# A change to a kernel

A Trainium2 kernel in raw Bass for eight cores. Each change is traced through the code before it is run; then its result is given, and at the end why.

## The inputs

From the reference program:

~~~python
kernel_name = 'mk_macaron_d1_jaxref_1024_57b0de'
~~~

The reference program's inputs, by name, type and shape, before any split over the cores:

~~~text
L0_attn_x: float32 [16, 2048, 1024]
L0_attn_mix_k: float32 [1, 1, 1024]
L0_attn_mix_v: float32 [1, 1, 1024]
L0_attn_mix_r: float32 [1, 1, 1024]
L0_attn_Wk: float32 [1024, 1024]
L0_attn_Wv: float32 [1024, 1024]
L0_attn_Wr: float32 [1024, 1024]
L0_attn_Wo: float32 [1024, 1024]
L0_attn_time_decay: float32 [16]
L0_attn_time_first: float32 [16]
L0_ffn_W_r: float32 [1024, 1024]
L0_ffn_W_k: float32 [1024, 1024]
L0_ffn_W_v: float32 [1024, 1024]
L0_ffn_mu_r: float32 [1024]
L0_ffn_mu_k: float32 [1024]
~~~

## The kernel

This version passes the check below.

~~~python
import contextlib
import numpy as np
import ml_dtypes
import concourse.bass as bass
import concourse.mybir as mybir
from concourse.bass_utils import run_bass_kernel_spmd
F32 = mybir.dt.float32
BF16 = mybir.dt.bfloat16
AF = mybir.ActivationFunctionType
ALU = mybir.AluOpType
NCORES = 8
SEQ = 2048
C = 1024
H = 16
ROWS = 2 * SEQ
BLK = 512
NBLK = SEQ // BLK
NPH = 6 * NBLK
WNAMES = ["fwkt", "fwrt", "fwvt", "wkt", "wvt", "wrt", "wot"]
MNAMES = ["mukt", "murt", "mxkt", "mxvt", "mxrt"]
RING = 6
LEAD = 16
PET = 3
def seq_of(p):
    return p % 2
def is_attn(p):
    return p % 6 in (2, 3)
def block_of(p):
    return p // 6
def ffn_no(p):
    return sum(not is_attn(q) for q in range(p))
def attn_no(p):
    return sum(is_attn(q) for q in range(p))
def n_mix(p):
    return 3 if is_attn(p) else 2
def mix_no(p):
    return sum(n_mix(q) for q in range(p))
def n_fill(p):
    return 32 if is_attn(p) else 24
def fill_no(p):
    return sum(n_fill(q) for q in range(p))
def n_early(p):
    return 2 if p < NPH and not is_attn(p - 1) else 0
def vr_fill():
    order = ["r0", "r1"]
    for j in range(8):
        order.append(f"v{j}")
        if j < 6:
            order.append(f"r{j + 2}")
    return order
VR = vr_fill()
def from_load(p):
    return p % 6 < 2
def _build_nc():
    nc = bass.Bass("TRN2", target_bir_lowering=False)
    x_d = nc.dram_tensor("x", [ROWS, C], F32, kind="ExternalInput").ap()
    out_d = nc.dram_tensor("out", [ROWS, C], F32, kind="ExternalOutput").ap()
    w_d = {n: nc.dram_tensor(n, [128, 8 * C], F32, kind="ExternalInput").ap()
           for n in WNAMES}
    idf_d = nc.dram_tensor("idf", [128, 128], BF16, kind="ExternalInput").ap()
    two_d = nc.dram_tensor("two", [128, 128], F32, kind="ExternalInput").ap()
    sml_d = nc.dram_tensor("sml", [128, 43], F32, kind="ExternalInput").ap()
    es = contextlib.ExitStack()
    sb = lambda name, shape, dt: es.enter_context(nc.sbuf_tensor(name, shape, dt))
    ps = lambda name, shape, dt: es.enter_context(nc.psum_tensor(name, shape, dt))
    sem = lambda name: es.enter_context(nc.semaphore(name))
    w_sb = {n: sb(n + "_s", [128, 8 * C], BF16) for n in WNAMES}
    w3 = {n: w_sb[n][:].rearrange("p (cc d) -> p cc d", cc=8) for n in WNAMES}
    R = [sb(f"R{s}", [128, 4 * C], F32) for s in range(2)]
    X = [sb(f"X{k}", [128, 8 * BLK], BF16) for k in range(3)]
    zfm = [sb(f"zfm{s}", [128, 8 * (LEAD + BLK)], BF16) for s in range(2)]
    z3 = [zfm[s][:].rearrange("p (cc t) -> p cc t", cc=8) for s in range(2)]
    ztm = [sb(f"ztm{k}", [128, C], BF16) for k in range(2)]
    E = sb("E", [128, 8 * BLK], F32)
    Eb = E[:].bitcast(BF16)
    S = sb("S", [128, BLK + 1], F32)
    two = sb("two_s", [128, 128], F32)
    sml = sb("sml_s", [128, 43], F32)
    small = sb("small", [128, 125], F32)
    omu = small[:, 0:40]
    dec = small[:, 40:43]
    st = [small[:, 43 + 12 * k:55 + 12 * k] for k in range(4)]
    mv = [small[:, 91 + 2 * k:93 + 2 * k] for k in range(4)]
    rn = [small[:, 99 + 2 * k:101 + 2 * k] for k in range(4)]
    scar = [small[:, 107 + 9 * s:116 + 9 * s] for s in range(2)]
    idb = w_sb["wot"][:, 0:128]
    G = [ps(f"G{k}", [128, 2 * BLK], F32) for k in range(RING // 2)]
    Tp = ps("Tp", [128, C], BF16)
    D = ps("D", [128, BLK], F32)
    ew = dec[:, 1:2]
    eu = dec[:, 2:3]
    def mu_ap(p, m, cc):
        k = 8 * (2 + m if is_attn(p) else m) + cc
        return sml[:, k:k + 1]
    def omu_ap(p, m, cc):
        k = 8 * (2 + m if is_attn(p) else m) + cc
        return omu[:, k:k + 1]
    def ek(j):
        return E[:, BLK * j:BLK * (j + 1)]
    def gj(j):
        return Eb[:, 2 * BLK * j:2 * BLK * j + BLK]
    def ka(j):
        return Eb[:, BLK * j:BLK * (j + 1)]
    def th(t):
        o = 4 * BLK + C * (t % 2)
        return E[:, o:o + C]
    def bank(f):
        o = BLK * (f % 2)
        return G[(f % RING) // 2][:, o:o + BLK]
    def banks(f):
        return G[(f % RING) // 2][:]
    def rtile(p, t):
        return R[seq_of(p)][:, C * t:C * (t + 1)]
    def slot_no(p, m):
        return (mix_no(p) + m + attn_no(p)) % 3
    def xslot(p, m):
        return X[slot_no(p, m)][:].rearrange("p (cc t) -> p cc t", cc=8)
    def gate(p, j):
        o = BLK * (j % 3)
        return X[slot_no(p, 0)][:].bitcast(F32)[:, o:o + BLK]
    def rden_of(p):
        return X[slot_no(p, 0)][:].bitcast(F32)[:, 3 * BLK:4 * BLK]
    def vbank(p, j):
        return bank(fill_no(p) + 8 + VR.index(f"v{j}"))
    def rbank(p, j):
        return bank(fill_no(p) + 8 + VR.index(f"r{j}"))
    sW = {n: [sem(f"w_{n}{k}") for k in range(8)] for n in WNAMES}
    sC = sem("consts")
    sLoad = [[sem(f"load{s}{t}") for t in range(4)] for s in range(2)]
    sStore = [[sem(f"store{s}{t}") for t in range(4)] for s in range(2)]
    sPro = sem("prologue_v")
    sDec = sem("decay")
    sT = sem("z_transposed")
    sTd = [sem("z_transposed_even"), sem("z_transposed_odd")]
    sK = sem("k_chunk")
    sR = sem("ffn_r_tile")
    sV = sem("ffn_v_tile")
    sAv = sem("attn_v_chunk")
    sAr = sem("attn_r_chunk")
    sDm = sem("den_matmul")
    sO = sem("attn_o_tile")
    aK = sem("k_evicted")
    aTf = sem("ffn_tanh")
    aTa = sem("attn_tanh")
    aD = sem("den_reciprocal")
    aN = sem("z_normed")
    aEv = sem("z_evicted")
    aZ = sem("z_before")
    aM = sem("mu_z")
    vKa = sem("ka_squared")
    vU = sem("ffn_gated")
    vR = sem("residual")
    vB = sem("bn_stats")
    vS = sem("mean_var")
    vX = sem("mixed")
    vE = sem("ek_sum")
    vDs = sem("den_steps")
    vEv = sem("ekv")
    vSc = sem("scanned")
    vNu = sem("num")
    vG = sem("g")
    gP = sem("rstd_steps")
    gR = sem("rstd")
    gOne = sem("tanh_and_one")
    gQ = sem("gate_over_den")
    def emptied():
        out = []
        for p in range(NPH):
            fi, ai = ffn_no(p), attn_no(p)
            out += [(aK, 8 * p + j + 1) for j in range(8)]
            if is_attn(p):
                for name in VR:
                    j = int(name[1])
                    out.append((vG if name[0] == "v" else aTa, 8 * ai + j + 1))
                for t in range(4):
                    out += [(vR, 4 * p + t + 1)] * 2
            else:
                for t in range(4):
                    out += [(aTf, 4 * fi + t + 1)] * 2
                    out += [(vU, 4 * fi + t + 1)] * 2
        return out
    EMPTIED = emptied()
    def used():
        out, last = {}, {}
        for p in range(NPH):
            fi, ai = ffn_no(p), attn_no(p)
            if is_attn(p):
                by = [(vG, 8 * ai + 8), (sAv, 8 * ai + 8), (sAr, 8 * ai + 8)]
            else:
                by = [(sK, 8 * p + 8), (sR, 4 * fi + 4)]
            for m in range(n_mix(p)):
                out[p, m] = last.get(slot_no(p, m))
                last[slot_no(p, m)] = by[m]
        return out
    USED = used()
    def tensor_program(t_):
        def bank_free(f):
            if f >= RING:
                t_.wait_ge(*EMPTIED[f - RING])
        def transposes(p, t):
            n = 4 * p + t
            t_.wait_ge(aN, n + 1)
            if n > 0:
                t_.wait_ge(aEv, n)
            z = ztm[n % 2]
            last = None
            for cc in range(8):
                last = t_.transpose(Tp[:, cc * 128:(cc + 1) * 128],
                                    z[:, cc * 128:(cc + 1) * 128], idb)
            last.then_inc(sT, 1)
        def weight_ready(p, name, k):
            if p in (0, 2):
                t_.wait_ge(sW[name][k], 16)
        def chunk(p, m, name, j, f):
            x = xslot(p, m)
            bank_free(f)
            weight_ready(p, name, j)
            last = None
            for cc in range(8):
                if j == 0:
                    t_.wait_ge(vX, 8 * (mix_no(p) + m) + cc + 1)
                last = t_.matmul(bank(f), w3[name][:, j, 128 * cc:128 * (cc + 1)],
                                 x[:, cc, :], start=cc == 0, stop=cc == 7)
            return last
        def token_tile(p, t, f, lhs, name):
            bank_free(f)
            bank_free(f + 1)
            last = None
            for cc in range(8):
                if t == 0:
                    weight_ready(p, name, cc)
                a = lhs(cc)
                t_.matmul(bank(f), a, w3[name][:, cc, 0:512],
                          start=cc == 0, stop=cc == 7)
                last = t_.matmul(bank(f + 1), a, w3[name][:, cc, 512:1024],
                                 start=cc == 0, stop=cc == 7)
            return last
        def k_stage(p, name):
            f0 = fill_no(p)
            for j in range(8):
                chunk(p, 0, name, j, f0 + j).then_inc(sK, 1)
                if j % 2 == 1 and 0 < p < PET - 1:
                    transposes(p + 1, j // 2)
        def ffn(p):
            f0, fi = fill_no(p) + 8, ffn_no(p)
            k_stage(p, "fwkt")
            t_.wait_ge(vX, 8 * (mix_no(p) + 2))
            x = xslot(p, 1)
            for t in range(4):
                c = slice(128 * t, 128 * (t + 1))
                token_tile(p, t, f0 + 4 * t, lambda cc: x[:, cc, c],
                           "fwrt").then_inc(sR, 1)
                if t == 0:
                    if p == 0:
                        for u in range(4):
                            transposes(1, u)
                    t_.wait_ge(vKa, 8 * fi + 8)
                token_tile(p, t, f0 + 4 * t + 2, lambda cc: ka(cc)[:, c],
                           "fwvt").then_inc(sV, 1)
        def attn(p):
            f0, ai = fill_no(p) + 8, attn_no(p)
            def o_pair(f, t, cc):
                a = gj(cc)[:, 128 * t:128 * (t + 1)]
                t_.matmul(bank(f), a, w3["wot"][:, cc, 0:512],
                          start=cc == 0, stop=cc == 7)
                return t_.matmul(bank(f + 1), a, w3["wot"][:, cc, 512:1024],
                                 start=cc == 0, stop=cc == 7)
            k_stage(p, "wkt")
            for i, name in enumerate(VR):
                j = int(name[1])
                if name[0] == "v":
                    chunk(p, 1, "wvt", j, f0 + i).then_inc(sAv, 1)
                else:
                    chunk(p, 2, "wrt", j, f0 + i).then_inc(sAr, 1)
                if i == 0:
                    t_.wait_ge(vE, 7 * (ai + 1))
                    if ai > 0:
                        t_.wait_ge(vDs, 3 * ai)
                    t_.matmul(D[:], two[:], S[:, 0:BLK], start=True,
                              stop=True).then_inc(sDm, 1)
            for ccs in (range(0, 6), range(6, 8)):
                for t in range(2):
                    f = f0 + 16 + 2 * t
                    if ccs[0] == 0:
                        bank_free(f)
                        bank_free(f + 1)
                    for cc in ccs:
                        weight_ready(p, "wot", cc)
                        t_.wait_ge(vG, 8 * ai + cc + 1)
                        last = o_pair(f, t, cc)
                    if ccs[-1] == 7:
                        last.then_inc(sO, 1)
            for t in range(2, 4):
                f = f0 + 16 + 2 * t
                bank_free(f)
                bank_free(f + 1)
                for cc in range(8):
                    last = o_pair(f, t, cc)
                last.then_inc(sO, 1)
        t_.wait_ge(sC, 16 * 3)
        for t in range(4):
            transposes(0, t)
        for p in range(NPH):
            if is_attn(p):
                attn(p)
            else:
                ffn(p)
    def vector_program(v):
        v.wait_ge(sC, 16 * 3)
        v.tensor_scalar(omu, sml[:, 0:40], -1.0, 1.0, ALU.mult, ALU.add)
        for s in range(2):
            v.memset(z3[s][:, :, 0:LEAD], 0.0)
        v.memset(small[:, 107:125], 0.0)
        v.drain().then_inc(sPro, 1)
        def stats(p, t):
            if p >= NPH:
                return
            n = 4 * p + t
            if from_load(p):
                v.wait_ge(sLoad[seq_of(p)][t], 16 * (block_of(p) + 1))
            else:
                v.wait_ge(vR, 4 * (p - 2) + t + 1)
            r = rtile(p, t)
            if n >= 4:
                v.wait_ge(vS, n - 3)
                v.wait_ge(gR, n - 3)
            v.bn_stats(st[n % 4][:, 0:6], r[:, 0:512])
            v.bn_stats(st[n % 4][:, 6:12], r[:, 512:1024]).then_inc(vB, 1)
            v.wait_ge(vB, n + 1)
            v.bn_aggr(mv[n % 4], st[n % 4]).then_inc(vS, 1)
        def mix(p, m, cc):
            if p >= NPH:
                return
            k = 8 * (mix_no(p) + m) + cc
            v.wait_ge(aM, k + 1)
            x = xslot(p, m)[:, cc, :]
            v.scalar_tensor_tensor(x, z3[seq_of(p)][:, cc,
                                                    LEAD - 1:LEAD + BLK - 1],
                                   omu_ap(p, m, cc), x, ALU.mult,
                                   ALU.add).then_inc(vX, 1)
        def late_mixes(p):
            return p > 0 and is_attn(p - 1)
        def ffn(p):
            fi, q, nx = ffn_no(p), p + 1, p + 2
            f0 = fill_no(p) + 8
            for j in range(8):
                v.wait_ge(aK, 8 * p + j + 1)
                v.tensor_mul(ka(j), ka(j), ka(j)).then_inc(vKa, 1)
                if p == 0 and j < 4:
                    stats(1, j)
                if late_mixes(p) and j < 4:
                    mix(p, 1, 4 + j)
                if j == 4 and from_load(q) and q > 1 and q < NPH:
                    stats(q, 3)
            for cc in range(8):
                mix(q, 0, cc)
            for t in range(4):
                v.wait_ge(sV, 4 * fi + t + 1)
                v.wait_ge(aTf, 4 * fi + t + 1)
                v.scalar_tensor_tensor(th(t), th(t), 1.0,
                                       banks(f0 + 4 * t + 2), ALU.add,
                                       ALU.mult).then_inc(vU, 1)
                mix(q, 1, 2 * t)
                v.wait_ge(vU, 4 * fi + t + 1)
                v.scalar_tensor_tensor(rtile(p, t), th(t), 0.25, rtile(p, t),
                                       ALU.mult, ALU.add).then_inc(vR, 1)
                mix(q, 1, 2 * t + 1)
                if not from_load(nx):
                    stats(nx, t)
                elif t > 0:
                    stats(nx, t - 1)
            if from_load(nx):
                pass
        def attn(p):
            ai, q, nx, s = attn_no(p), p + 1, p + 2, seq_of(p)
            f0 = fill_no(p) + 8
            es_ = S[:, 0:BLK]
            sx = S[:, 0:BLK]
            sy = S[:, 1:BLK + 1]
            ewb = ew.broadcast_to([128, BLK])
            rden = rden_of(p)
            for j in range(8):
                v.wait_ge(aK, 8 * p + j + 1)
                if j == 1:
                    if ai > 0:
                        v.wait_ge(vNu, 8 * ai)
                    v.tensor_add(es_, ek(0), ek(1)).then_inc(vE, 1)
                if j > 1:
                    v.wait_ge(vE, 7 * ai + j - 1)
                    v.tensor_add(es_, es_, ek(j)).then_inc(vE, 1)
                mix(p, 2, j)
                if late_mixes(p) and j < 4:
                    mix(p, 1, 4 + j)
            cb = scar[s][:, 8:9]
            v.wait_ge(sDm, ai + 1)
            v.tensor_copy(S[:, 0:1], cb)
            v.tensor_tensor_scan(sy, ewb, D[:], cb, ALU.mult,
                                 ALU.add).then_inc(vDs, 1)
            if ai > 0:
                v.wait_ge(gQ, 8 * ai)
            v.tensor_scalar(rden, D[:], eu, 2e-6, ALU.mult,
                            ALU.max).then_inc(vDs, 1)
            v.wait_ge(vDs, 3 * ai + 2)
            v.tensor_copy(cb, S[:, BLK:BLK + 1])
            v.tensor_add(rden, rden, sx).then_inc(vDs, 1)
            def gated(j):
                v.wait_ge(gQ, 8 * ai + j + 1)
                v.wait_ge(vNu, 8 * ai + j + 1)
                v.tensor_mul(gj(j), vbank(p, j), gate(p, j)).then_inc(vG, 1)
            def ekv(j):
                v.wait_ge(sAv, 8 * ai + j + 1)
                v.tensor_mul(vbank(p, j), ek(j), vbank(p, j)).then_inc(vEv, 1)
            ekv(0)
            for j in range(8):
                n = vbank(p, j)
                if j > 0:
                    v.wait_ge(vNu, 8 * ai + j)
                else:
                    v.wait_ge(vDs, 3 * ai + 3)
                cj = scar[s][:, j:j + 1]
                v.tensor_copy(S[:, 0:1], cj)
                if j > 0:
                    gated(j - 1)
                v.wait_ge(vEv, 8 * ai + j + 1)
                v.tensor_tensor_scan(sy, ewb, n, cj, ALU.mult,
                                     ALU.add).then_inc(vSc, 1)
                if j < 7:
                    ekv(j + 1)
                v.wait_ge(vSc, 8 * ai + j + 1)
                v.tensor_copy(cj, S[:, BLK:BLK + 1])
                v.scalar_tensor_tensor(n, n, eu, sx, ALU.mult,
                                       ALU.add).then_inc(vNu, 1)
            gated(7)
            mix(q, 0, 0)
            mix(q, 0, 1)
            for t in range(4):
                v.wait_ge(sO, 4 * ai + t + 1)
                v.tensor_add(rtile(p, t), rtile(p, t),
                             banks(f0 + 16 + 2 * t)).then_inc(vR, 1)
                if t < 3:
                    mix(q, 0, 2 * t + 2)
                    mix(q, 0, 2 * t + 3)
                if t > 0:
                    stats(nx, t - 1)
            stats(nx, 3)
            for cc in range(4):
                mix(q, 1, cc)
        for t in range(4):
            stats(0, t)
        for m in range(2):
            for cc in range(8):
                mix(0, m, cc)
        for p in range(NPH):
            if is_attn(p):
                attn(p)
            else:
                ffn(p)
    def scalar_program(s_):
        s_.wait_ge(sC, 16 * 3)
        s_.activation(dec[:, 0:1], sml[:, 40:41], AF.Exp)
        s_.activation(dec[:, 2:3], sml[:, 41:42], AF.Exp)
        s_.drain()
        s_.activation(dec[:, 1:2], dec[:, 0:1], AF.Exp, scale=-1.0)
        s_.drain().then_inc(sDec, 1)
        s_.wait_ge(sPro, 1)
        def tile_transposed(n):
            if n < 4 * PET:
                s_.wait_ge(sT, n + 1)
            else:
                s_.wait_ge(sTd[n % 2], 16 * ((n - 4 * PET) // 2 + 1))
        def norm(p, t):
            if p >= NPH:
                return
            n = 4 * p + t
            s_.wait_ge(gR, n + 1)
            if n >= 2:
                tile_transposed(n - 2)
            s_.activation(ztm[n % 2][:], rtile(p, t), AF.Identity,
                          bias=rn[n % 4][:, 1:2],
                          scale=rn[n % 4][:, 0:1]).then_inc(aN, 1)
        def evict_z(p, t):
            n = 4 * p + t
            if t == 0 and p >= 2:
                s_.wait_ge(vX, 8 * mix_no(p - 1))
                s_.wait_ge(aM, 8 * mix_no(p - 1))
                s_.wait_ge(aZ, 2 * p - 2)
            tile_transposed(n)
            s_.copy(z3[seq_of(p)][:, :,
                                  LEAD + 128 * t:LEAD + 128 * (t + 1)],
                    Tp[:].rearrange("p (cc t) -> p cc t",
                                    cc=8)).then_inc(aEv, 1)
        def column_before(p):
            if p >= NPH:
                return
            z = z3[seq_of(p)]
            k = (p % 6) // 2
            if p >= 2:
                s_.wait_ge(vX, 8 * mix_no(p - 1))
                s_.wait_ge(aZ, 2 * p - 2)
            s_.copy(z[:, :, LEAD - 1:LEAD], z[:, :, k:k + 1]).then_inc(aZ, 1)
        def column_kept(p):
            z = z3[seq_of(p)]
            k = (p % 6) // 2
            if p < PET:
                s_.wait_ge(aEv, 4 * p + 4)
            else:
                tile_transposed(4 * p + 2)
                tile_transposed(4 * p + 3)
            s_.wait_ge(aZ, 2 * p + 1)
            s_.copy(z[:, :, k:k + 1],
                    z[:, :, LEAD + BLK - 1:LEAD + BLK]).then_inc(aZ, 1)
        def mu_z(p, m, cc):
            if p >= NPH:
                return
            k = mix_no(p) + m
            if cc == 0:
                if m == 0:
                    column_kept(p)
                if USED[p, m]:
                    s_.wait_ge(*USED[p, m])
            s_.activation(xslot(p, m)[:, cc, :],
                          z3[seq_of(p)][:, cc, LEAD:LEAD + BLK], AF.Identity,
                          scale=mu_ap(p, m, cc)).then_inc(aM, 1)
        def after_relu(p, j):
            q = p + 1
            if q < PET:
                if j == 1:
                    evict_z(q, 0)
                    norm(q, 2)
                elif j == 3:
                    evict_z(q, 1)
                elif j == 5:
                    evict_z(q, 2)
                elif j == 6:
                    norm(q, 3)
                    column_before(q)
                elif j == 7:
                    evict_z(q, 3)
            elif j == 1:
                norm(q, 2)
            elif j == 4:
                norm(q, 3)
            elif j == 7:
                column_before(q)
        def ffn(p):
            fi, q, nx = ffn_no(p), p + 1, p + 2
            f0 = fill_no(p)
            for j in range(8):
                s_.wait_ge(sK, 8 * p + j + 1)
                s_.activation(ka(j), bank(f0 + j), AF.Relu).then_inc(aK, 1)
                if p > 0:
                    after_relu(p, j)
            if p == 0:
                column_before(1)
                norm(1, 0)
                norm(1, 1)
                evict_z(1, 0)
                norm(1, 2)
                evict_z(1, 1)
                norm(1, 3)
                evict_z(1, 2)
                evict_z(1, 3)
            for cc in range(8):
                mu_z(q, 0, cc)
            for t in range(4):
                s_.wait_ge(sR, 4 * fi + t + 1)
                if t >= 2:
                    s_.wait_ge(vR, 4 * p + t - 1)
                elif p > 0:
                    s_.wait_ge(vR, 4 * p)
                s_.activation(th(t), banks(f0 + 8 + 4 * t), AF.Tanh,
                              scale=0.5).then_inc(aTf, 1)
                if t < 2:
                    for cc in range(4):
                        mu_z(q, 1, 4 * t + cc)
                elif t - 2 < n_early(nx):
                    norm(nx, t - 2)
        def attn(p):
            ai, q, nx = attn_no(p), p + 1, p + 2
            f0 = fill_no(p)
            rden = rden_of(p)
            mu_z(p, 2, 0)
            for j in range(8):
                s_.wait_ge(sK, 8 * p + j + 1)
                if j == 4:
                    s_.wait_ge(vR, 4 * p)
                s_.activation(ek(j), bank(f0 + j), AF.Exp).then_inc(aK, 1)
                if j < 7:
                    mu_z(p, 2, j + 1)
            for j in range(8):
                s_.wait_ge(sAr, 8 * ai + j + 1)
                if j >= 3:
                    s_.wait_ge(vG, 8 * ai + j - 2)
                s_.activation(gate(p, j), rbank(p, j), AF.Tanh,
                              scale=0.5).then_inc(aTa, 1)
                if j == 1:
                    s_.wait_ge(vDs, 3 * ai + 3)
                    s_.activation(rden, rden, AF.Ln).then_inc(aD, 1)
                    s_.wait_ge(aD, 2 * ai + 1)
                    s_.activation(rden, rden, AF.Exp,
                                  scale=-1.0).then_inc(aD, 1)
                elif j >= 2 and j < 6:
                    norm(q, j - 2)
                elif j == 6:
                    column_before(q)
            for cc in range(8):
                mu_z(q, 0, cc)
            for cc in range(4):
                mu_z(q, 1, cc)
            for t in range(n_early(nx)):
                norm(nx, t)
            for cc in range(4, 8):
                mu_z(q, 1, cc)
        column_before(0)
        norm(0, 0)
        norm(0, 1)
        evict_z(0, 0)
        norm(0, 2)
        evict_z(0, 1)
        norm(0, 3)
        evict_z(0, 2)
        evict_z(0, 3)
        for m in range(2):
            for cc in range(8):
                mu_z(0, m, cc)
        for p in range(NPH):
            if is_attn(p):
                attn(p)
            else:
                ffn(p)
    def gpsimd_program(g):
        def weight(nm, first, behind):
            for k in range(first, behind):
                c = slice(C * k, C * (k + 1))
                g.dma_start(w_sb[nm][:, c], w_d[nm][:, c]).then_inc(sW[nm][k], 16)
        def rstd(p, t):
            if p >= NPH:
                return
            n = 4 * p + t
            r, m = rn[n % 4], mv[n % 4]
            g.wait_ge(vS, n + 1)
            if n >= 4:
                g.wait_ge(aN, n - 3)
            g.tensor_scalar(r[:, 1:2], m[:, 1:2], 1.0, 1e-5, ALU.mult,
                            ALU.add).then_inc(gP, 1)
            g.wait_ge(gP, 2 * n + 1)
            g.tensor_tensor(r[:, 0:1], r[:, 1:2], sml[:, 42:43],
                            ALU.pow).then_inc(gP, 1)
            g.wait_ge(gP, 2 * n + 2)
            g.tensor_scalar(r[:, 1:2], m[:, 0:1], -1.0, r[:, 0:1], ALU.mult,
                            ALU.mult).then_inc(gR, 1)
        g.wait_ge(sLoad[0][0], 16)
        weight("fwkt", 0, 8)
        g.wait_ge(sC, 16 * 3)
        for t in range(4):
            rstd(0, t)
        weight("fwrt", 0, 8)
        weight("fwvt", 0, 8)
        for t in range(4):
            rstd(1, t)
        for nm in WNAMES[3:6]:
            weight(nm, 0, 8)
        for p in range(NPH):
            if is_attn(p):
                ai = attn_no(p)
                rden = rden_of(p)
                for j in range(8):
                    g.wait_ge(aTa, 8 * ai + j + 1)
                    g.tensor_scalar(gate(p, j), gate(p, j), 1.0, None,
                                    ALU.add).then_inc(gOne, 1)
                    if j == 0:
                        g.wait_ge(aD, 2 * (ai + 1))
                    g.wait_ge(gOne, 8 * ai + j + 1)
                    g.tensor_mul(gate(p, j), gate(p, j),
                                 rden).then_inc(gQ, 1)
            if p == 1:
                g.wait_ge(sT, 4 * PET)
                weight("wot", 0, 8)
            for t in range(4):
                rstd(p + 2, t)
    def sync_program(y):
        def rows(p, t):
            o = SEQ * seq_of(p) + BLK * block_of(p) + 128 * t
            return slice(o, o + 128)
        y.dma_start(sml[:], sml_d).then_inc(sC, 16)
        y.dma_start(idb, idf_d).then_inc(sC, 16)
        y.dma_start(two[:], two_d).then_inc(sC, 16)
        for p in range(2):
            if p == 1:
                y.wait_ge(sW["fwkt"][5], 16)
            for t in range(4):
                y.dma_start(rtile(p, t),
                            x_d[rows(p, t), :]).then_inc(sLoad[p][t], 16)
        def transposed(p, t):
            if p < PET or p >= NPH:
                return
            n = 4 * p + t
            if t == 0:
                y.wait_ge(vX, 8 * mix_no(p - 1))
                y.wait_ge(aM, 8 * mix_no(p - 1))
                y.wait_ge(aZ, 2 * p - 2)
            y.wait_ge(aN, n + 1)
            y.dma_start_transpose(
                z3[seq_of(p)][:, :, LEAD + 128 * t:LEAD + 128 * (t + 1)],
                ztm[n % 2][:]).then_inc(sTd[n % 2], 16)
        def stored(p, t):
            s, b = seq_of(p), block_of(p)
            y.wait_ge(vR, 4 * p + t + 1)
            y.dma_start(out_d[rows(p, t), :],
                        rtile(p, t)).then_inc(sStore[s][t], 16)
            if b + 1 < NBLK:
                y.wait_ge(sStore[s][t], 16 * (b + 1))
                y.dma_start(rtile(p, t),
                            x_d[rows(p + 2, t), :]).then_inc(sLoad[s][t], 16)
        for p in range(NPH):
            for t in range(n_early(p + 1), 4):
                transposed(p + 1, t)
            if p % 6 < 4:
                for t in range(n_early(p + 2)):
                    transposed(p + 2, t)
            else:
                stored(p, 0)
                stored(p, 1)
                transposed(p + 2, 0)
                stored(p, 2)
                transposed(p + 2, 1)
                stored(p, 3)
        for s in range(2):
            for t in range(4):
                y.wait_ge(sStore[s][t], 16 * NBLK)
        y.nop()
    with nc.Block() as block:
        @block.tensor
        def _(tensor):
            tensor_program(tensor)
        @block.vector
        def _(vector):
            vector_program(vector)
        @block.scalar
        def _(scalar):
            scalar_program(scalar)
        @block.sync
        def _(sync):
            sync_program(sync)
        @block.gpsimd
        def _(gpsimd):
            gpsimd_program(gpsimd)
    es.close()
    return nc
def kernel(L0_attn_x, L0_attn_mix_k, L0_attn_mix_v, L0_attn_mix_r,
           L0_attn_Wk, L0_attn_Wv, L0_attn_Wr, L0_attn_Wo,
           L0_attn_time_decay, L0_attn_time_first,
           L0_ffn_W_r, L0_ffn_W_k, L0_ffn_W_v, L0_ffn_mu_r, L0_ffn_mu_k):
    f32 = np.float32
    x = np.ascontiguousarray(np.asarray(L0_attn_x, dtype=f32))
    def rows_by_chunk(w):
        a = np.asarray(w, dtype=f32).T.reshape(8, 128, C)
        return np.ascontiguousarray(a.transpose(1, 0, 2).reshape(128, 8 * C))
    def cols_by_chunk(w):
        a = np.asarray(w, dtype=f32).T.reshape(8, 128, 8, 128)
        return np.ascontiguousarray(a.transpose(1, 2, 0, 3).reshape(128, 8 * C))
    def by_head(w):
        a = np.asarray(w, dtype=f32).reshape(128, 8, C).transpose(1, 0, 2)
        return cols_by_chunk(a.reshape(C, C))
    def rows_by_head(w):
        return np.ascontiguousarray(
            np.asarray(w, dtype=f32).T.reshape(128, 8 * C))
    weights = {
        "fwkt": cols_by_chunk(L0_ffn_W_k), "fwrt": rows_by_chunk(L0_ffn_W_r),
        "fwvt": rows_by_chunk(L0_ffn_W_v), "wkt": by_head(L0_attn_Wk),
        "wvt": by_head(L0_attn_Wv), "wrt": by_head(L0_attn_Wr),
        "wot": rows_by_head(L0_attn_Wo),
    }
    def mutile(v):
        return np.asarray(v, dtype=f32).reshape(8, 128).T
    def per_partition(v):
        return np.repeat(np.asarray(v, dtype=f32).reshape(H), 128 // H)[:, None]
    sml = np.ascontiguousarray(np.concatenate(
        [mutile(L0_ffn_mu_k), mutile(L0_ffn_mu_r), mutile(L0_attn_mix_k),
         mutile(L0_attn_mix_v), mutile(L0_attn_mix_r),
         per_partition(L0_attn_time_decay), per_partition(L0_attn_time_first),
         np.full((128, 1), -0.5, f32)], axis=1))
    head = np.arange(128) // (128 // H)
    consts = {
        "idf": np.eye(128, dtype=f32).astype(ml_dtypes.bfloat16),
        "two": np.where(head[:, None] == head[None, :], f32(2), f32(0)),
        "sml": sml,
    }
    nc = _build_nc()
    in_maps = []
    for c in range(NCORES):
        m = {"x": np.ascontiguousarray(x[2 * c:2 * c + 2].reshape(ROWS, C))}
        m.update(weights)
        m.update(consts)
        in_maps.append(m)
    res = run_bass_kernel_spmd(nc, in_maps, core_ids=list(range(NCORES)))
    out = np.stack([np.asarray(r["out"], dtype=f32) for r in res.results])
    return out.reshape(16, 2048, 1024)
~~~

## The check

Each version is built for the chip and then run in the instruction-level simulator with its race detector on. The run must end, and the outputs must be finite and agree with the reference within bounds. A version can fail by a data race, a semaphore race, a deadlock, NaN or inf, wrong values, a read of memory that it has not written, or a refusal by the build. The simulator fills memory that was never written with NaN and refuses most reads of bytes that still belong to an earlier tile. The race detector takes semaphore waits and drains, with what follows from them, as order. Queue order serves between TensorE's matmuls and transposes, except in the row-tile case below; on another engine it does not order a compute instruction's write after an earlier compute instruction's read, whatever the distance. It also counts as data races, when nothing orders them, two engines on one PSUM bank and 32-partition quadrant, reads included; two matmuls from different row tiles of one tiling mode into one bank and quadrant; and two Pool instructions in which different Q7 cores both read or both write the same 16 partitions, the cores being counted from each operand's start partition. A wait on an engine's compute instruction covers its earlier compute instructions. Most reads of SBUF or PSUM bytes last written under another tensor's name are refused, padding included.

## Change 1, to the kernel above

~~~diff
--- before.py
+++ after.py
@@ -35,20 +35,34 @@
     return 3 if is_attn(p) else 2
 def mix_no(p):
     return sum(n_mix(q) for q in range(p))
+def mix_count(p, m, cc):
+    n = 8 * (mix_no(p) + m) + cc + 1
+    if is_attn(p) and is_attn(p - 1):
+        if m == 1 and cc >= 4:
+            n += cc - 3
+        elif m == 2 and cc < 4:
+            n += cc - 4
+    return n
 def n_fill(p):
-    return 32 if is_attn(p) else 24
+    return 30 if is_attn(p) else 24
 def fill_no(p):
     return sum(n_fill(q) for q in range(p))
 def n_early(p):
-    return 2 if p < NPH and not is_attn(p - 1) else 0
+    if p >= NPH or is_attn(p - 1):
+        return 0
+    return 1 if from_load(p) else 2
 def vr_fill():
-    order = ["r0", "r1"]
-    for j in range(8):
-        order.append(f"v{j}")
-        if j < 6:
-            order.append(f"r{j + 2}")
+    order = ["v0", "r0"]
+    for j in range(1, 8):
+        order += [f"r{j}", f"v{j}"]
     return order
 VR = vr_fill()
+def by_sums(p):
+    return p % 6 in (4, 5)
+def stat_no(p):
+    return 4 * sum(not by_sums(q) for q in range(p))
+def sum_no(p):
+    return 4 * sum(by_sums(q) for q in range(p))
 def from_load(p):
     return p % 6 < 2
 def _build_nc():
@@ -81,12 +95,14 @@
     dec = small[:, 40:43]
     st = [small[:, 43 + 12 * k:55 + 12 * k] for k in range(4)]
     mv = [small[:, 91 + 2 * k:93 + 2 * k] for k in range(4)]
+    sm = [small[:, 43 + 12 * k:46 + 12 * k] for k in range(4)]
     rn = [small[:, 99 + 2 * k:101 + 2 * k] for k in range(4)]
     scar = [small[:, 107 + 9 * s:116 + 9 * s] for s in range(2)]
     idb = w_sb["wot"][:, 0:128]
     G = [ps(f"G{k}", [128, 2 * BLK], F32) for k in range(RING // 2)]
-    Tp = ps("Tp", [128, C], BF16)
-    D = ps("D", [128, BLK], F32)
+    TD = ps("TD", [128, 2 * BLK], F32)
+    Tp = TD[:, 0:BLK].bitcast(BF16)
+    D = TD[:, BLK:2 * BLK]
     ew = dec[:, 1:2]
     eu = dec[:, 2:3]
     def mu_ap(p, m, cc):
@@ -109,6 +125,8 @@
         return G[(f % RING) // 2][:, o:o + BLK]
     def banks(f):
         return G[(f % RING) // 2][:]
+    def obanks(p, t):
+        return TD[:] if t == 0 else banks(fill_no(p) + 22 + 2 * t)
     def rtile(p, t):
         return R[seq_of(p)][:, C * t:C * (t + 1)]
     def slot_no(p, m):
@@ -146,6 +164,7 @@
     aN = sem("z_normed")
     aEv = sem("z_evicted")
     aZ = sem("z_before")
+    aSq = sem("squares_summed")
     aM = sem("mu_z")
     vKa = sem("ka_squared")
     vU = sem("ffn_gated")
@@ -160,6 +179,7 @@
     vNu = sem("num")
     vG = sem("g")
     gP = sem("rstd_steps")
+    gMn = sem("minus_mean")
     gR = sem("rstd")
     gOne = sem("tanh_and_one")
     gQ = sem("gate_over_den")
@@ -172,7 +192,7 @@
                 for name in VR:
                     j = int(name[1])
                     out.append((vG if name[0] == "v" else aTa, 8 * ai + j + 1))
-                for t in range(4):
+                for t in range(1, 4):
                     out += [(vR, 4 * p + t + 1)] * 2
             else:
                 for t in range(4):
@@ -218,7 +238,7 @@
             last = None
             for cc in range(8):
                 if j == 0:
-                    t_.wait_ge(vX, 8 * (mix_no(p) + m) + cc + 1)
+                    t_.wait_ge(vX, mix_count(p, m, cc))
                 last = t_.matmul(bank(f), w3[name][:, j, 128 * cc:128 * (cc + 1)],
                                  x[:, cc, :], start=cc == 0, stop=cc == 7)
             return last
@@ -259,12 +279,21 @@
                            "fwvt").then_inc(sV, 1)
         def attn(p):
             f0, ai = fill_no(p) + 8, attn_no(p)
-            def o_pair(f, t, cc):
+            def o_pair(t, cc):
                 a = gj(cc)[:, 128 * t:128 * (t + 1)]
-                t_.matmul(bank(f), a, w3["wot"][:, cc, 0:512],
+                o = obanks(p, t)
+                t_.matmul(o[:, 0:512], a, w3["wot"][:, cc, 0:512],
                           start=cc == 0, stop=cc == 7)
-                return t_.matmul(bank(f + 1), a, w3["wot"][:, cc, 512:1024],
+                return t_.matmul(o[:, 512:1024], a,
+                                 w3["wot"][:, cc, 512:1024],
                                  start=cc == 0, stop=cc == 7)
+            def o_banks_free(t):
+                if t == 0:
+                    t_.wait_ge(vDs, 3 * ai + 3)
+                    t_.wait_ge(aEv, 4 * PET)
+                else:
+                    bank_free(f0 + 14 + 2 * t)
+                    bank_free(f0 + 15 + 2 * t)
             k_stage(p, "wkt")
             for i, name in enumerate(VR):
                 j = int(name[1])
@@ -275,28 +304,24 @@
                 if i == 0:
                     t_.wait_ge(vE, 7 * (ai + 1))
                     if ai > 0:
-                        t_.wait_ge(vDs, 3 * ai)
+                        t_.wait_ge(vR, 4 * (p - 1 if is_attn(p - 1)
+                                            else p - 5) + 1)
                     t_.matmul(D[:], two[:], S[:, 0:BLK], start=True,
                               stop=True).then_inc(sDm, 1)
             for ccs in (range(0, 6), range(6, 8)):
-                for t in range(2):
-                    f = f0 + 16 + 2 * t
+                for t in range(3):
                     if ccs[0] == 0:
-                        bank_free(f)
-                        bank_free(f + 1)
+                        o_banks_free(t)
                     for cc in ccs:
                         weight_ready(p, "wot", cc)
                         t_.wait_ge(vG, 8 * ai + cc + 1)
-                        last = o_pair(f, t, cc)
+                        last = o_pair(t, cc)
                     if ccs[-1] == 7:
                         last.then_inc(sO, 1)
-            for t in range(2, 4):
-                f = f0 + 16 + 2 * t
-                bank_free(f)
-                bank_free(f + 1)
-                for cc in range(8):
-                    last = o_pair(f, t, cc)
-                last.then_inc(sO, 1)
+            o_banks_free(3)
+            for cc in range(8):
+                last = o_pair(3, cc)
+            last.then_inc(sO, 1)
         t_.wait_ge(sC, 16 * 3)
         for t in range(4):
             transposes(0, t)
@@ -322,11 +347,12 @@
                 v.wait_ge(vR, 4 * (p - 2) + t + 1)
             r = rtile(p, t)
             if n >= 4:
-                v.wait_ge(vS, n - 3)
+                v.wait_ge(vS, stat_no(p - 1) + t + 1 if not by_sums(p - 1)
+                          else stat_no(p - 1))
                 v.wait_ge(gR, n - 3)
             v.bn_stats(st[n % 4][:, 0:6], r[:, 0:512])
             v.bn_stats(st[n % 4][:, 6:12], r[:, 512:1024]).then_inc(vB, 1)
-            v.wait_ge(vB, n + 1)
+            v.wait_ge(vB, stat_no(p) + t + 1)
             v.bn_aggr(mv[n % 4], st[n % 4]).then_inc(vS, 1)
         def mix(p, m, cc):
             if p >= NPH:
@@ -350,27 +376,32 @@
                     stats(1, j)
                 if late_mixes(p) and j < 4:
                     mix(p, 1, 4 + j)
-                if j == 4 and from_load(q) and q > 1 and q < NPH:
-                    stats(q, 3)
-            for cc in range(8):
-                mix(q, 0, cc)
+                if j in (3, 7) and from_load(q) and q > 1:
+                    stats(q, 2 if j == 3 else 3)
+            spread = from_load(q) and q > 1
+            if not spread:
+                for cc in range(8):
+                    mix(q, 0, cc)
             for t in range(4):
                 v.wait_ge(sV, 4 * fi + t + 1)
                 v.wait_ge(aTf, 4 * fi + t + 1)
                 v.scalar_tensor_tensor(th(t), th(t), 1.0,
                                        banks(f0 + 4 * t + 2), ALU.add,
                                        ALU.mult).then_inc(vU, 1)
-                mix(q, 1, 2 * t)
+                mixes = ([(t // 2, 4 * (t % 2) + i) for i in range(4)]
+                         if spread else [(1, 2 * t), (1, 2 * t + 1)])
+                half = len(mixes) // 2
+                for m, cc in mixes[:half]:
+                    mix(q, m, cc)
                 v.wait_ge(vU, 4 * fi + t + 1)
                 v.scalar_tensor_tensor(rtile(p, t), th(t), 0.25, rtile(p, t),
                                        ALU.mult, ALU.add).then_inc(vR, 1)
-                mix(q, 1, 2 * t + 1)
+                for m, cc in mixes[half:]:
+                    mix(q, m, cc)
                 if not from_load(nx):
                     stats(nx, t)
-                elif t > 0:
-                    stats(nx, t - 1)
-            if from_load(nx):
-                pass
+                elif t >= 2:
+                    stats(nx, t - 2)
         def attn(p):
             ai, q, nx, s = attn_no(p), p + 1, p + 2, seq_of(p)
             f0 = fill_no(p) + 8
@@ -431,18 +462,17 @@
                 v.scalar_tensor_tensor(n, n, eu, sx, ALU.mult,
                                        ALU.add).then_inc(vNu, 1)
             gated(7)
-            mix(q, 0, 0)
-            mix(q, 0, 1)
+            for cc in range(6):
+                mix(q, 0, cc)
             for t in range(4):
                 v.wait_ge(sO, 4 * ai + t + 1)
-                v.tensor_add(rtile(p, t), rtile(p, t),
-                             banks(f0 + 16 + 2 * t)).then_inc(vR, 1)
-                if t < 3:
-                    mix(q, 0, 2 * t + 2)
-                    mix(q, 0, 2 * t + 3)
-                if t > 0:
-                    stats(nx, t - 1)
-            stats(nx, 3)
+                v.wait_ge(gR, 4 * (nx - 1) + t + 1)
+                v.scalar_tensor_tensor(rtile(p, t), rtile(p, t), 1.0,
+                                       obanks(p, t),
+                                       ALU.mult, ALU.add,
+                                       accum_out=sm[t][:, 0:1]).then_inc(vR, 1)
+                if t < 2:
+                    mix(q, 0, 6 + t)
             for cc in range(4):
                 mix(q, 1, cc)
         for t in range(4):
@@ -475,9 +505,21 @@
             s_.wait_ge(gR, n + 1)
             if n >= 2:
                 tile_transposed(n - 2)
+            if by_sums(p):
+                s_.wait_ge(aSq, sum_no(p) + (4 if is_attn(p - 1) else t + 1))
             s_.activation(ztm[n % 2][:], rtile(p, t), AF.Identity,
                           bias=rn[n % 4][:, 1:2],
                           scale=rn[n % 4][:, 0:1]).then_inc(aN, 1)
+        def squares(p, t):
+            if p >= NPH:
+                return
+            k, n = sum_no(p) + t, 4 * p + t
+            s_.wait_ge(gMn, k + 1)
+            tile_transposed(n - 2 if t < 2 or not is_attn(p - 1) else n - 4)
+            if k > 0:
+                s_.wait_ge(aSq, k)
+            s_.activation(ztm[n % 2][:], rtile(p, t), AF.Square, bias=sm[t][:, 1:2],
+                          accum_out=sm[t][:, 2:3]).then_inc(aSq, 1)
         def evict_z(p, t):
             n = 4 * p + t
             if t == 0 and p >= 2:
@@ -536,6 +578,24 @@
                     column_before(q)
                 elif j == 7:
                     evict_z(q, 3)
+            elif from_load(q):
+                if j == 4:
+                    norm(q, 1)
+                elif j == 7:
+                    norm(q, 2)
+                    norm(q, 3)
+                    column_before(q)
+            elif by_sums(q):
+                if j == 2:
+                    squares(q, 2)
+                elif j == 3:
+                    squares(q, 3)
+                elif j == 5:
+                    norm(q, 2)
+                elif j == 6:
+                    norm(q, 3)
+                elif j == 7:
+                    column_before(q)
             elif j == 1:
                 norm(q, 2)
             elif j == 4:
@@ -560,8 +620,10 @@
                 norm(1, 3)
                 evict_z(1, 2)
                 evict_z(1, 3)
-            for cc in range(8):
-                mu_z(q, 0, cc)
+            spread = from_load(q) and q > 1
+            if not spread:
+                for cc in range(8):
+                    mu_z(q, 0, cc)
             for t in range(4):
                 s_.wait_ge(sR, 4 * fi + t + 1)
                 if t >= 2:
@@ -570,11 +632,22 @@
                     s_.wait_ge(vR, 4 * p)
                 s_.activation(th(t), banks(f0 + 8 + 4 * t), AF.Tanh,
                               scale=0.5).then_inc(aTf, 1)
-                if t < 2:
+                if spread:
+                    if t == 0:
+                        for cc in range(8):
+                            mu_z(q, 0, cc)
+                    elif t < 3:
+                        for cc in range(4):
+                            mu_z(q, 1, 4 * t - 4 + cc)
+                    else:
+                        for u in range(n_early(nx)):
+                            norm(nx, u)
+                elif t < 2:
                     for cc in range(4):
                         mu_z(q, 1, 4 * t + cc)
-                elif t - 2 < n_early(nx):
-                    norm(nx, t - 2)
+                elif t == 3:
+                    for u in range(n_early(nx)):
+                        norm(nx, u)
         def attn(p):
             ai, q, nx = attn_no(p), p + 1, p + 2
             f0 = fill_no(p)
@@ -587,6 +660,8 @@
                 s_.activation(ek(j), bank(f0 + j), AF.Exp).then_inc(aK, 1)
                 if j < 7:
                     mu_z(p, 2, j + 1)
+                if by_sums(q) and j in (2, 5):
+                    squares(q, 2 if j == 2 else 3)
             for j in range(8):
                 s_.wait_ge(sAr, 8 * ai + j + 1)
                 if j >= 3:
@@ -607,10 +682,14 @@
                 mu_z(q, 0, cc)
             for cc in range(4):
                 mu_z(q, 1, cc)
+            squares(nx, 0)
+            for cc in range(4, 6):
+                mu_z(q, 1, cc)
+            squares(nx, 1)
+            for cc in range(6, 8):
+                mu_z(q, 1, cc)
             for t in range(n_early(nx)):
                 norm(nx, t)
-            for cc in range(4, 8):
-                mu_z(q, 1, cc)
         column_before(0)
         norm(0, 0)
         norm(0, 1)
@@ -638,17 +717,28 @@
                 return
             n = 4 * p + t
             r, m = rn[n % 4], mv[n % 4]
-            g.wait_ge(vS, n + 1)
+            if by_sums(p):
+                g.wait_ge(aSq, sum_no(p) + t + 1)
+                mean, var, by = sm[t][:, 1:2], sm[t][:, 2:3], 1.0 / C
+            else:
+                g.wait_ge(vS, stat_no(p) + t + 1)
+                mean, var, by = m[:, 0:1], m[:, 1:2], 1.0
             if n >= 4:
                 g.wait_ge(aN, n - 3)
-            g.tensor_scalar(r[:, 1:2], m[:, 1:2], 1.0, 1e-5, ALU.mult,
+            g.tensor_scalar(r[:, 1:2], var, by, 1e-5, ALU.mult,
                             ALU.add).then_inc(gP, 1)
             g.wait_ge(gP, 2 * n + 1)
             g.tensor_tensor(r[:, 0:1], r[:, 1:2], sml[:, 42:43],
                             ALU.pow).then_inc(gP, 1)
             g.wait_ge(gP, 2 * n + 2)
-            g.tensor_scalar(r[:, 1:2], m[:, 0:1], -1.0, r[:, 0:1], ALU.mult,
-                            ALU.mult).then_inc(gR, 1)
+            g.tensor_scalar(r[:, 1:2], mean, 1.0 if by_sums(p) else -1.0,
+                            r[:, 0:1], ALU.mult, ALU.mult).then_inc(gR, 1)
+        def minus_mean(p, t):
+            if p >= NPH:
+                return
+            g.wait_ge(vR, 4 * (p - 2) + t + 1)
+            g.tensor_scalar(sm[t][:, 1:2], sm[t][:, 0:1], -1.0 / C, None,
+                            ALU.mult).then_inc(gMn, 1)
         g.wait_ge(sLoad[0][0], 16)
         weight("fwkt", 0, 8)
         g.wait_ge(sC, 16 * 3)
@@ -676,8 +766,18 @@
             if p == 1:
                 g.wait_ge(sT, 4 * PET)
                 weight("wot", 0, 8)
-            for t in range(4):
-                rstd(p + 2, t)
+            if is_attn(p):
+                minus_mean(p + 2, 0)
+                minus_mean(p + 2, 1)
+                rstd(p + 2, 0)
+                minus_mean(p + 2, 2)
+                rstd(p + 2, 1)
+                minus_mean(p + 2, 3)
+                rstd(p + 2, 2)
+                rstd(p + 2, 3)
+            else:
+                for t in range(4):
+                    rstd(p + 2, t)
     def sync_program(y):
         def rows(p, t):
             o = SEQ * seq_of(p) + BLK * block_of(p) + 128 * t
@@ -719,11 +819,9 @@
                 for t in range(n_early(p + 2)):
                     transposed(p + 2, t)
             else:
-                stored(p, 0)
-                stored(p, 1)
+                for t in range(3):
+                    stored(p, t)
                 transposed(p + 2, 0)
-                stored(p, 2)
-                transposed(p + 2, 1)
                 stored(p, 3)
         for s in range(2):
             for t in range(4):
~~~

### Trace

1. Hunks in order.
 - `mix_count`, a new wait value for `vX` in `chunk`.
 - `n_fill` for attention 32→30; `n_early` 1 for load phases; `VR` becomes v0,r0,r1,v1,…,r7,v7.
 - `by_sums` (p%6 in 4,5), `stat_no`, `sum_no`; `sm[k]` aliases `st[k]` columns 0..2.
 - `Tp` and `D` become halves of one tensor `TD`; `obanks(p,0)` is `TD`.
 - New semaphores `aSq`, `gMn`. EMPTIED loses two attention entries.
 - Tensor: o tiles 0..2 run in two cc passes, and the D wait changes.
 - Vector: the residual becomes `scalar_tensor_tensor` with `accum_out`; phases 4,5 lose bn stats; mixes are respread.
 - Scalar: `squares`. Pool: `minus_mean`. Sync: store order.

2. Fill accounting. An attention phase has 8 k + 16 VR + 6 for tiles 1..3 = 30. `obanks(p,t)` = `fill_no+22+2t`: t=1 gives 24 = f0+16, and `o_banks_free(1)` uses f0+16, f0+17. These agree. `fill_no` stays even, and 24 and 30 are multiples of 6, so tile pairs are aligned. `EMPTIED` has 8+16+6 entries. Consistent.

3. VR order and slots. v0 is fill 8, r0 9, r1 10, v1 11, r2 12, v2 13, r3 14, v3 15, r4 16. Fill 14 (r3) needs fill 8 emptied: `vG` 1. Fill 11 (v1) needs k5 (`aK`), fill 15 (v3) needs r0's successor 9, `aTa` 1, and r5 (18) needs fill 12, `aTa` 3. r4 (16) needs fill 10, `aTa` 2; v4 (17) needs `vG` 2. Does a cycle form? `vG` 1 needs `vNu` 1 and `gQ` 1; `gQ` 1 needs `aD` 2, which scalar issues after `aTa` 2 (r1, fill 10, which needs k4 only). `gated(0)` runs at j=1 after ekv(1), which needs v1 (fill 11) only. `gated(1)` sits at j=2 after `ekv(2)` at j=1, needing v2 (fill 13, k7). `gated(2)` follows ekv(3): v3 at fill 15, after r3 at 14, which needs `vG` 1. All precede. General: `gated(j)` needs v(j+1) at fill 11+2j, needing EMPTIED of 5+2j, the r(j-1)… with `vG` ≤ j-2 in queue. The scalar tanh j waits `vG` j-2. Closed.

4. Bank sharing between D and `ekv`: separate banks. `D` is read by the scan and rden; the matmul into `D` follows v0 and waits `vE`. vE 7 needs vector `aK` 8 and, inside that loop, `mix(p,2,j)`, needing `aM` from scalar, interleaved as before. The scalar `mu_z(p,2,0)` waits `USED`. v0 now needs the mixed m=1 before `sDm`; previously r0, needing m=2.

5. `mix_count`. In p=3 (p-1 attention), vector emits `mix(3,1,0..3)` at the end of phase 2, then per j<4: `mix(3,2,j)` and `mix(3,1,4+j)`. So relative to base B=8*mix_no: after m=0 (8) and m=1 cc0..3 (12), the order is m2c0 (13), m1c4 (14), m2c1 (15), m1c5 (16), …, m1c7 (20), m2c4 (21). `mix_count(m=1,cc=4)` = 8+4+1+1=14; cc=7: 16+4=20. m=2,cc=0: 17-4=13; cc=3: 20-1=19. Right. For p=4 (ffn after attention) only m=1 is late and in order; the ffn waits 8*(mix_no+2).

6. For p=2, `mix(2,2,j)` is in order, and m=1 came from phase 1. For p=6, `spread`: vector does t=0 (0,0..3), t=1 (0,4..7), t=2 (1,0..3), t=3 (1,4..7); scalar emits `mu_z` m=0 after the t=0 tanh, m=1 in t=1,2. Vector at t=0 waits `aM`, after tanh 0. No cycle: tanh 2 waits `vR` 4p+1, vector's t=0, whose mixes need only mu_z m=0 0..1, issued after tanh 0. tanh 3 waits `vR` 4p+2, needing (0,4..5) and ffn tile 1. Fine.

7. Is the mix write slot safe? `USED` is by (p,m), issued by `mu_z` on scalar, unchanged. With spread, slots for p+1=6 m=0 were used by earlier phases; phase 5's own m slots are other numbers. Closed by `s_.wait_ge(*USED[p, m])`.

8. bn stats of phase q=6 in p=5: `nx=7` has stats at t=2,3 for tiles 0,1; p=5, j=3,7 does `stats(6,2)` and `stats(6,3)`, since `from_load(6)`. Phase 4 did `stats(6,0..1)` at t=2,3. For p=6, q=7 likewise j=3,7. For p=23, q=24: `from_load(24)` true, so `stats(24,2)` returns through `p >= NPH`; `mix` returns too. vS order for phase 6: 0,1 (phase 4), 2,3 (phase 5), then 7's 0,1. `stat_no(6)`=16. Increasing. 

9. `stats(p,t)` waits `vS` for the previous phase's buffer. For p=6, `by_sums(5)`: `stat_no(5)`=16 and `gR` n-3, i.e. tile (5,t) rstd. `stats(6,0)` in phase 4 t=2 needs `gR` 21. Pool's `rstd(5,0)` comes in phase 3's Pool part, needing squares(5,0) issued by scalar in attn(3). `stats(6,0)` overwrites `st[0]` = `sm[0]`; last readers: `rstd(5,0)` on Pool (gR) and squares(5,0) (through aSq to gR). Covered. In phase 5 j=3, `stats(6,2)` needs `gR` 23 = rstd(5,2), whose squares(5,2) come in scalar ffn(4) `after_relu` j=2. Fine.

10. Residual writes `sm[t][:,0:1]` with `wait_ge(gR, 4*(nx-1)+t+1)`. For p=2, nx=4: gR of phase 3 tile t. `st[t]` was last written by stats(3,t) in phase 1, read by own bn_aggr; the same-engine write after read needs order: `bn_aggr`→vS→Pool rstd→gR covers it. For p=3: gR of phase 4 tile t. Pool rstd(4,t) needs squares(4,t): tiles 0,1 in scalar attn(2) end, tiles 2,3 in attn(3) j=2,5. No dependence on residual 3. gR covers sm reads.

11. Squares timing. `squares(4,0)` in attn(2) end waits `gMn` 1, from vR of phase 2 tile 0, which needs PE o tiles, needing `vG` 8, `gQ`; scalar already issued these tanh. But vector must run `mix(q,0,0..5)` before the residuals, needing `mu_z(3,0)`, issued earlier. Good. Vector's residual t=1.. then `mix(q,0,7)`, and `mix(q,1,0..3)` need mu_z(q,1,0..3), issued before squares. Good.

12. `squares` writes `ztm[n%2]` before norm. `tile_transposed(n-2)` for t<2: squares(4,0), n=16, waits tile 14 (3,2), transposed by sync. norm(3,2), norm(3,3) are issued in attn(2) j=4,5. Sync in p=2: transposed(3,0..3), n_early(3)=0. Good. n_early(4)=0.

13. Phase 3: squares(4,2), n=18, `not is_attn(3)` is false, so waits n-4=14 only; it writes ztm[0] in ek stage j=2. norm(4,0),(4,1) come later in attn(3) tanh part. So squares 16, 18 both write ztm[0] before norm 16: write-after-write on scalar, same engine; `if k>0: wait aSq,k` orders them. norm(4,t) waits `aSq` sum_no+4. Then norm 16 waits `gR` 17. Closed.

14. Phase 5: squares(5,0),(5,1) at end of attn(3), n=20, waits tile 18 transposed: norm(4,2),(4,3) issued earlier. Then norm(5,0),(5,1), `n_early(5)`=2 as is_attn(4) false. `norm(5,0)` waits aSq sum_no(5)+1. Then ffn(4): squares(5,2) waits tile 20 transposed. Sync in p=3 (p%6<4): transposed(4,0..3) and then n_early(5)=2: transposed(5,0),(5,1), each after `vX` 8*mix_no(4), `aM`, `aZ` 2*5-2=8. vX 8*mix_no(4) needs all of phase 3's mixes. Fine.

15. Pool ordering in attn p=2: minus_mean(4,0),(4,1), rstd(4,0) waits aSq 1 ; minus_mean(4,2), rstd(4,1), minus_mean(4,3), rstd(4,2) waits aSq 3, given in scalar attn(3) j=2. Squares(4,2) needs gMn 3, before it. rstd(4,2) then waits aN n-3 = 15: issued. Squares(4,3) needs gMn 4, before rstd(4,2). For p=3: minus_mean(5,0),(5,1), rstd(5,0) waits aN 17 =norm(4,0). Then minus_mean(5,2), rstd(5,1) waits aSq, aN 18. Fine. But Pool in attn(3) starts only after rstd(4,3), needing squares at j=5; no dependence on Pool in attn(3). Good.

16. Vector residual in p=3 waits gR of (4,t); available. Does `sm` in phase 4/5 alias conflict: residual(3,t) writes sm[t] for phase 5 after gR(4,t), yes.

17. `TD`: `obanks(p,0)` writes both banks. D readers end by `vDs` 3ai+3. Tp's last use is evict of phase 2, `aEv` 12. Phase 2's transposes occur in p=1 `k_stage`. Next D matmul waits `vR`: for p=3, 4*2+1=9 = residual(2,0); for p=8, `p-5`=3: 13. Good. The two-bank VectorE read of `TD` is as `banks`. The D tail scan reads `D[:]`, now an AP indexed again; `two` unaffected. The bitcast of an AP slice to BF16 gives 1024 columns, as `Eb` does for E.

18. PSUM collision in TD: Tp bank and D bank stay distinct. Size is 4 KiB; G 12 KiB; total 16 KiB.

19. `accum_out` on `scalar_tensor_tensor`: inputs are one SBUF, one PSUM, scalar 1.0; whether the accumulator takes this form, the Trainium skill gives only the general accumulator read as a second instruction. The sum is over the row; squares use bias -mean, giving the variance; rstd scales by 1/C; r1 = (-mean)*rstd. Values agree. Pool's `var*by+1e-5` matches.

20. n_early for load phases =1: scalar norm(6,0) in ffn(4), t=3; then `after_relu` in ffn(5), j=4 norm(6,1), j=7 norm(6,2),(6,3). Sync in p=4 runs stored(4,0..2), transposed(6,0), stored(4,3). `stats(6,0)` (phase 4, t=2) needs load (6,0), already queued; transposed(6,0) needs `aN` 25 from scalar's t=3; `stats(6,3)`, moved to phase 5 j=7, needs stored(4,3), which follows. norm(6,3) at scalar j=7 follows `aK` 8. No loop.

21. o tiles, first pass: t=2 (f0+18, f0+19) needs VR entries 12, 13 = r6, v6, so `vG` 7; every VR matmul is already issued, so vector reaches it. Fills f0+20, f0+21 need r7 and v7. The next phase's first fill waits `vR` 4p+2. Last phases: p=23 with q=24 returns early in `mix`, `mu_z`, `norm`.

22. Weighing. No fault was followed to a failure. The riskiest new access is the residual's write into `sm[t]` over the aliased bn buffer, closed by `v.wait_ge(gR, 4 * (nx - 1) + t + 1)`; next is the o tile in `TD`, closed by `vDs` 3ai+3 and the `vR` wait before D. What remains is the legality of `accum_out` in that instruction. The forecast is a pass.

Verdict before the run: it passes the check (chance of passing: 80 in 100).

### Result

The version passed the check. It also gave the right result on a Trainium2 chip.

## Why change 1 passed

A near version failed with a data race:

~~~text
RaceCondition: Single-core race (core 0)
READ(X0) without proper synchronization with prior op WRITE(X0) which is DVE instruction #218, but this READ is only synchronized with DVE instructions through #217.
Prior Instruction I-7019 : DVE TensorScalarPtr out=[dt.bfloat16@X0_set+2048:[[4096, 128], [1, 512]]] in=[dt.bfloat16@zfm1_set+2127:[[4224, 128], [1, 512]], dt.float32@small_set+28:[[125, 128], [1, 1]], dt.bfloat16@X0_set+2048:[[4096, 128], [1, 512]]] op0=AluOpType.mult reverse0=False op1=AluOpType.add reverse1=False apply_transpose=False is_tensor_scalar_addr=False is_scalar_tensor_tensor=True is_tensor_tensor_scan=False negate_second_output=False  update:S[mixed]++1
[cut]
~~~

From that version to this one:

~~~diff
--- before.py
+++ after.py
@@ -36,4 +36,12 @@
 def mix_no(p):
     return sum(n_mix(q) for q in range(p))
+def mix_count(p, m, cc):
+    n = 8 * (mix_no(p) + m) + cc + 1
+    if is_attn(p) and is_attn(p - 1):
+        if m == 1 and cc >= 4:
+            n += cc - 3
+        elif m == 2 and cc < 4:
+            n += cc - 4
+    return n
 def n_fill(p):
     return 30 if is_attn(p) else 24
@@ -231,5 +239,5 @@
             for cc in range(8):
                 if j == 0:
-                    t_.wait_ge(vX, 8 * (mix_no(p) + m) + cc + 1)
+                    t_.wait_ge(vX, mix_count(p, m, cc))
                 last = t_.matmul(bank(f), w3[name][:, j, 128 * cc:128 * (cc + 1)],
                                  x[:, cc, :], start=cc == 0, stop=cc == 7)
~~~

The easiest place to break is v0, now first in VR: `order = ["v0", "r0"]`. In the second of two attention phases in a row, vector emits `mix(p, 2, j)` and then `mix(p, 1, 4 + j)`. In phase 3, with 56 `vX` counts before it, m=2 chunk 0 makes count 69 and m=1 chunk 4 makes 70. The plain formula gives 69 for m=1, cc=4; `mix_count` gives 70, and 70, 72, 74, 76 for cc 4 to 7.

The near version kept the plain count. Its unsynchronised write is m=1, cc=4, phase 3 or the same place in a later group: `small_set+28` is `omu` column 8·3+4, `zfm1_set+2127` is 4·528+15, `X0_set+2048` is 4·512, and `slot_no(3, 1)` is 0. The read was ordered through #217, likely the m=2 chunk 0 mix, while #218 wrote the data. The message does not name the reader, but the only waits that the repair raises are v0's for cc 4 to 7, so it is the v0 matmul.

The kernel before change 1 had the same formula, but r0 came first and its m=2 waits reached all 24 mixes before any v0 read. The rule, from the code and the message: a counted wait covers instructions in the order of increments, not the chunk it was meant for.

The trace in hindsight. The forecast was right. Step 5 decided it: its relative counts 14 and 20 for m=1, and 13 and 19 for m=2, recount correctly, though step 22 named other accesses as riskiest and step 5 did not say that r0 had covered v0 before. Step 3 has two false phrases. "needs r0's successor 9": fill 9 is r0 itself. "the r(j-1)… with `vG` ≤ j-2 in queue": fill 5+2j is v(j-2), not r(j-1), from j=3, so the wait is `vG` j-1 (v4 needs 2); `gated(j-2)` still precedes `gated(j)`, so no cycle follows. The result settles step 19's open doubt: `accum_out` on `scalar_tensor_tensor` built and gave right values, on a chip too.

To carry over. When a change reorders which consumer runs first, recount each semaphore threshold against the producer's real emission order, above all where two series are interleaved and a later-numbered wait used to cover an earlier one.
